# A change to a kernel

A Trainium2 kernel in raw Bass. Each change is traced through the code before it is run; then its result is given, and at the end why.

## The inputs

From the reference program:

~~~python
kernel_name = 'mk_decoder_postln_d4_seqx_r8_1f97e3'
~~~

The reference program's inputs, by name, type and shape:

~~~text
x: float32 [2, 512, 128]
ctx_1024: float32 [2, 154, 128]
itok_BxS2_0_2047: int32 [2, 154]
itok_BxS_0_511: int32 [2, 512]
mask_BxS2_bk0: bool [2, 154]
L0_attn_x_r: float32 [1, 1, 128]
L0_attn_x_w: float32 [1, 1, 128]
L0_attn_x_k: float32 [1, 1, 128]
L0_attn_x_v: float32 [1, 1, 128]
L0_attn_x_a: float32 [1, 1, 128]
L0_attn_x_g: float32 [1, 1, 128]
L0_attn_w0: float32 [1, 1, 128]
L0_attn_w1: float32 [128, 64]
L0_attn_w2: float32 [64, 128]
L0_attn_a0: float32 [1, 1, 128]
L0_attn_a1: float32 [128, 64]
L0_attn_a2: float32 [64, 128]
L0_attn_v0: float32 [1, 1, 128]
L0_attn_v1: float32 [128, 32]
L0_attn_v2: float32 [32, 128]
L0_attn_g1: float32 [128, 128]
L0_attn_g2: float32 [128, 128]
L0_attn_k_k: float32 [1, 1, 128]
L0_attn_k_a: float32 [1, 1, 128]
L0_attn_r_k: float32 [2, 64]
L0_attn_Wr: float32 [128, 128]
L0_attn_Wk: float32 [128, 128]
L0_attn_Wv: float32 [128, 128]
L0_attn_Wo: float32 [128, 128]
L0_attn_ln_w: float32 [128]
L0_attn_ln_b: float32 [128]
L0_xattn_ln_x_g: float32 [128]
L0_xattn_ln_x_b: float32 [128]
L0_xattn_ln_l_g: float32 [128]
L0_xattn_ln_l_b: float32 [128]
L0_xattn_q_gamma: float32 [64]
L0_xattn_k_gamma: float32 [64]
L0_xattn_W_q: float32 [128, 128]
L0_xattn_W_kv: float32 [128, 256]
L0_xattn_W_out: float32 [128, 128]
L0_xattn_b_out: float32 [128]
L0_ffn_router_w: float32 [32, 128]
L0_ffn_router_bias: float32 [32]
L0_ffn_gate_w: float32 [32, 128, 128]
L0_ffn_up_w: float32 [32, 128, 128]
L0_ffn_down_w: float32 [32, 128, 128]
L0_ffn_sgate_w: float32 [512, 128]
L0_ffn_sup_w: float32 [512, 128]
L0_ffn_sdown_w: float32 [128, 512]
L1_attn_w_Q: float32 [128, 128]
L1_attn_w_K: float32 [128, 128]
L1_attn_w_V: float32 [128, 128]
L1_xattn_Wq: float32 [128, 128]
L1_xattn_bq: float32 [128]
L1_xattn_Wk: float32 [128, 128]
L1_xattn_bk: float32 [128]
L1_xattn_Wv: float32 [128, 128]
L1_xattn_bv: float32 [128]
L1_xattn_Wo: float32 [128, 128]
L1_xattn_bo: float32 [128]
L1_ffn_Wqkv: float32 [6, 128, 3072]
L1_ffn_q_scale: float32 [6, 64]
L1_ffn_k_scale: float32 [6, 64]
L1_ffn_Wo: float32 [6, 1024, 128]
L1_ffn_ln_g: float32 [6, 128]
L1_ffn_ln_b: float32 [6, 128]
L1_ffn_W1: float32 [6, 128, 682]
L1_ffn_b1: float32 [6, 682]
L1_ffn_W2: float32 [6, 341, 128]
L1_ffn_b2: float32 [6, 128]
L2_attn_in_proj_weight: float32 [384, 128]
L2_attn_in_proj_bias: float32 [384]
L2_attn_out_w: float32 [128, 128]
L2_attn_out_b: float32 [128]
L2_attn_rel_pe: float32 [129, 8]
L2_xattn_Wq: float32 [128, 128]
L2_xattn_bq: float32 [128]
L2_xattn_Wk: float32 [128, 128]
L2_xattn_bk: float32 [128]
L2_xattn_Wv: float32 [128, 128]
L2_xattn_bv: float32 [128]
L2_xattn_Wo: float32 [128, 128]
L2_xattn_bo: float32 [128]
L2_ffn_W_experts: float32 [8, 128, 128]
L2_ffn_b_experts: float32 [8, 128]
L2_ffn_W_router: float32 [8, 128]
L2_ffn_b_router: float32 [8]
L3_attn_w_qkv: float32 [128, 3072]
L3_attn_w_gates: float32 [128, 16]
L3_attn_w_out: float32 [1024, 128]
L3_xattn_w_kv_comp: float32 [128, 32]
L3_xattn_w_q_down: float32 [128, 48]
L3_xattn_w_q_up: float32 [48, 1024]
L3_xattn_w_q_rope: float32 [48, 1024]
L3_xattn_w_k_up: float32 [32, 1024]
L3_xattn_w_k_rope: float32 [32, 64]
L3_xattn_w_v_up: float32 [32, 1024]
L3_xattn_w_out: float32 [1024, 128]
L3_ffn_proj: float32 [128, 16]
L3_ffn_C1: float32 [16, 64]
L3_ffn_Win1: float32 [129, 64]
L3_ffn_Wout1: float32 [512, 64]
L3_ffn_C2: float32 [16, 64]
L3_ffn_Win2: float32 [513, 64]
L3_ffn_Wout2: float32 [128, 64]
~~~

## The kernel

This version passes the check below. Parts that the changes do not touch are left out, as marked.

~~~python
from contextlib import ExitStack, contextmanager
import numpy as np
import concourse.bass as bass
from concourse import mybir
F32 = mybir.dt.float32
I32 = mybir.dt.int32
ALU = mybir.AluOpType
ACT = mybir.ActivationFunctionType
AX = mybir.AxisListType.X
P = 128
B = 2
S = 512
N = B * S
TILES = N // P
SK = 154
KT = 77
CT = B * SK
BIG = 3.0e37
BLK = 512
NB = N // BLK
LN_EPS = 1e-5
H16, D8 = 16, 8
D64 = 64
INNER = 1024
WC = INNER // P
DEPTH = 6
DI = 341
WIN = 32
REL = 64
EXT = 384
def shape_constants():
# ... lines 32 to 55 left out
    half = np.arange(0, D64, 2, dtype=np.float64)
# ... lines 57 to 87 left out
class Core:
# ... lines 89 to 92 left out
        self.const = {}
# ... lines 94 to 96 left out
    def buffer(self, mem, shape, name="work", dtype=F32):
        self.count += 1
        return mem.enter_context(self.nc.sbuf_tensor(f"{name}_{self.count}", list(shape), dtype))[:]
    def bank(self, i, n=1):
        return self.ps[:, i:i + n, :].rearrange("p b c -> p (b c)")
    @contextmanager
    def stage(self, *names):
# ... lines 104 to 111 left out
                def _(sp):
                    for tag, dst, src in orders:
                        sp.dma_start(dst, src).then_inc(self.fetched[tag][0], 16)
            if stale:
                @block.gpsimd
                def _(pool):
                    for s in stale:
                        pool.sem_clear(s)
# ... lines 120 to 129 left out
            def _(sp):
                for tag in tags:
                    sp.wait_ge(*self.fetched[tag])
# ... lines 133 to 145 left out
        def _(sp):
            for dst, src in pairs[0::2]:
                sp.dma_start(dst, src).then_inc(by_sync, 16)
            sp.wait_ge(by_sync, 16 * len(pairs[0::2]))
        if pairs[1::2]:
            @block.scalar
            def _(act):
                for dst, src in pairs[1::2]:
                    act.dma_start(dst, src).then_inc(by_act, 16)
                act.wait_ge(by_act, 16 * len(pairs[1::2]))
def products(core, jobs, ring=8):
# ... lines 157 to 167 left out
    with core.stage("product_done", "emptied_by_act", "emptied_by_dve") as (block, product_done, emptied_a, emptied_v):
# ... lines 169 to 180 left out
        def _(act):
            for j, (out, terms, func, scale, bias) in enumerate(jobs):
                if by_act[j]:
                    act.wait_ge(product_done, j + 1)
                    nc.scalar.activation(out, spot(j), func or ACT.Identity, scale=scale,
                                         bias=0.0 if bias is None else bias).then_inc(emptied_a, 1)
        @block.vector
        def _(dve):
            for j, (out, terms, func, scale, bias) in enumerate(jobs):
                if not by_act[j]:
                    dve.wait_ge(product_done, j + 1)
                    if bias is None:
                        ins = nc.vector.tensor_scalar(out, spot(j), scale, None, ALU.mult)
                    else:
                        ins = nc.vector.tensor_scalar(out, spot(j), scale, bias, ALU.mult, ALU.add)
                    ins.then_inc(emptied_v, 1)
def transposes(core, jobs, ring=8):
# ... lines 198 to 202 left out
    def whole(j):
        out, ins = jobs[j]
# ... lines 205 to 208 left out
    with core.stage("turned", "copied_by_act", "copied_by_dve") as (block, turned, copied_a, copied_v):
        @block.tensor
        def _(pe):
            for j, (out, ins) in enumerate(jobs):
                if j >= ring:
                    pe.wait_ge(copied_v if j % 2 else copied_a, (j - ring) // 2 + 1)
                for k, a in enumerate(ins):
                    mm = nc.tensor.transpose(spot(j, k), a, core.const["ident"][0:a.shape[0], 0:a.shape[0]])
                mm.then_inc(turned, 1)
        @block.scalar
        def _(act):
            for j in range(0, len(jobs), 2):
                act.wait_ge(turned, j + 1)
                nc.scalar.copy(jobs[j][0], whole(j)).then_inc(copied_a, 1)
        if len(jobs) > 1:
            @block.vector
            def _(dve):
                for j in range(1, len(jobs), 2):
                    dve.wait_ge(turned, j + 1)
                    nc.vector.tensor_copy(jobs[j][0], whole(j)).then_inc(copied_v, 1)
def normalise(core, src, dst, blocks, gain=None, shift=None, terms=None, bias=None, relu_eps=None):
    nc = core.nc
    eps = core.const["cols"][:, 0:1]
    with ExitStack() as mem:
        width = sum(b - a for a, b in blocks)
        centred = core.buffer(mem, [P, width])
        square = core.buffer(mem, [P, width])
        block, projected, summed, mean_done, centred_done, squared, var_done, rooted, dve_step, normed = \
            mem.enter_context(core.stage("projected", "residual_added", "mean_done", "centred", "squared", "var_done",
                                         "std_done", "dve_step", "normed"))
        def cols(t, k):
            a, b = blocks[k]
            return t[:, a:b]
        def own(t, k):
            a = blocks[0][0]
            return t[:, blocks[k][0] - a:blocks[k][1] - a]
        def bank(k, what):
            return core.bank(3 * (k % 2) + what)[:, 0:blocks[k][1] - blocks[k][0]]
        @block.tensor
        def _(pe):
            for k in range(len(blocks)):
                if k >= 2:
# ... lines 251 to 257 stand in the diff
                    pe.wait_ge(summed, k + 1)
                nc.tensor.matmul(bank(k, 1), core.const["mean"][:], cols(src, k), start=True, stop=True).then_inc(mean_done, 1)
            for k in range(len(blocks)):
                pe.wait_ge(squared, k + 1)
                nc.tensor.matmul(bank(k, 2), core.const["mean"][:], own(square, k), start=True, stop=True).then_inc(var_done, 1)
        @block.scalar
        def _(act):
            for k in range(len(blocks)):
                act.wait_ge(centred_done, k + 1)
                nc.scalar.activation(own(square, k), own(centred, k), ACT.Square).then_inc(squared, 1)
            for k in range(len(blocks)):
                act.wait_ge(var_done, k + 1)
                nc.scalar.activation(own(square, k), bank(k, 2), ACT.Sqrt, bias=eps).then_inc(rooted, 1)
        @block.vector
        def _(dve):
            link = chained(dve, dve_step)
            if terms:
                for k in range(len(blocks)):
                    dve.wait_ge(projected, k + 1)
                    if bias is None:
                        nc.vector.tensor_tensor(cols(src, k), bank(k, 0), cols(src, k), ALU.add).then_inc(summed, 1)
                    else:
                        nc.vector.scalar_tensor_tensor(cols(src, k), bank(k, 0), bias, cols(src, k), ALU.add, ALU.add) \
                            .then_inc(summed, 1)
                dve.wait_ge(summed, len(blocks))
            for k in range(len(blocks)):
                dve.wait_ge(mean_done, k + 1)
                nc.vector.tensor_tensor(own(centred, k), cols(src, k), bank(k, 1), ALU.subtract).then_inc(centred_done, 1)
            dve.wait_ge(centred_done, len(blocks))
            for k in range(len(blocks)):
                dve.wait_ge(rooted, k + 1)
                link(nc.vector.reciprocal(own(square, k), own(square, k)))
                ins = nc.vector.tensor_tensor(cols(dst, k), own(centred, k), own(square, k), ALU.mult)
                if gain is not None:
                    link(ins)
                    ins = nc.vector.tensor_scalar(cols(dst, k), cols(dst, k), gain, shift, ALU.mult, ALU.add)
                ins.then_inc(normed, 1)
XBLOCKS = [(0, BLK), (BLK, N)]
def attend(core, units, keytiles, out_width, outs, scale, parts_of=None, nk=None, lead=0, stream=None, scale_of=None):
# ... lines 297 to 299 left out
    G = 2 if 2 * nk <= BLK and 2 * kt * P <= BLK else 1
    groups = [units[i:i + G] for i in range(0, len(units), G)]
    n = len(groups)
    sb = -(-G * nk // BLK)
    tb = -(-G * kt * P // BLK)
    SR, TR = (3, 3) if sb == 1 else (2, 1)
    RING = 3
# ... lines 307 to 317 left out
    with ExitStack() as mem:
        prob = core.buffer(mem, [P, RING, G, lead + nk], "prob")
        turned = core.buffer(mem, [P, RING, G, kt * P], "turned")
# ... lines 321 to 329 left out
        def copied(eng, i):
            eng.wait_ge(copied_a if i % 2 else copied_v, i // 2 + 1)
        def spread(eng, copy, done, i):
# ... lines 333 to 335 left out
            for a, b, m in runs:
                ins = copy(turned[0:m, i % RING, :, P * a:P * b], turned_at(i)[0:m, :, P * a:P * b])
            ins.then_inc(done, 1)
        if stream:
            @block.sync
            def _(sp):
                for t in range(n * G // heads):
                    if t >= 2:
                        sp.wait_ge(max_found, heads // G * (t - 1))
                    for dst, src in stream(t):
                        sp.dma_start(dst, src).then_inc(streamed[t % 2], 16)
# ... lines 347 to 383 left out
        def _(act):
            for i in range(n):
# ... lines 386 to 390 left out
                for g, unit in enumerate(groups[i]):
                    src = masked[:, i % RING, g, :] if parts_of and parts_of(unit) else score(i)[:, g, :]
                    ins = nc.scalar.activation(prob[:, i % RING, g, lead:], src, ACT.Exp, bias=top[:, i % RING, 1, g:g + 1],
                                               scale=scale_of(groups[i])[:, g:g + 1] if scale_of else scale,
                                               accum_out=sums[:, i // per % 2, unit[1] % hb:unit[1] % hb + 1])
                ins.then_inc(probs_ready, 1)
# ... lines 397 to 402 left out
        def _(dve):
# ... lines 404 to 412 left out
            added = 0
# ... lines 414 to 416 left out
            for i in range(n):
# ... lines 418 to 424 left out
                if not (parts_of and parts_of(groups[i][0])):
                    ins = nc.vector.reduce_max(best, score(i), AX)
                else:
                    for g, unit in enumerate(groups[i]):
                        parts = parts_of(unit)
                        for k, (a, b, what) in enumerate(parts):
                            to = best[:, g:g + 1] if len(parts) == 1 else tops[:, k:k + 1]
                            into = masked[:, i % RING, g, a:b]
                            if what.shape[-1] == 1:
                                ins = nc.vector.tensor_scalar(into, score(i)[:, g, a:b], what, -BIG, ALU.add, ALU.max, accum_out=to)
                            else:
                                ins = nc.vector.tensor_tensor_reduce(into, score(i)[:, g, a:b], what, 1.0, -BIG, ALU.add, ALU.max, to)
                            if len(parts) > 1:
                                ins.then_inc(parts_added, 1)
                                added += 1
                        if len(parts) > 1:
                            dve.wait_ge(parts_added, added)
                            ins = nc.vector.reduce_max(best[:, g:g + 1], tops[:, 0:len(parts)], AX)
                ins.then_inc(max_found, 1)
                dve.wait_ge(max_found, i + 1)
                if scale_of:
                    ins = nc.vector.scalar_tensor_tensor(top[:, i % RING, 1, :], best, -1.0, scale_of(groups[i]), ALU.mult, ALU.mult)
                else:
                    ins = nc.vector.tensor_scalar(top[:, i % RING, 1, :], best, -scale, None, ALU.mult)
                ins.then_inc(max_negated, 1)
                if i >= ahead and (i - ahead) % 2 == 0:
                    spread(dve, nc.vector.tensor_copy, copied_v, i - ahead)
                if i >= per + ahead and (i - ahead) % per == 0:
                    finish((i - ahead) // per - 1)
            for i in range(n - ahead, n):
                if i % 2 == 0:
# ... lines 456 to 461 stand in the diff
    m = W.shape[1]
    return [plain(outT[0:m, a:min(a + BLK, n)], [(W[:], srcT[0:W.shape[0], a:min(a + BLK, n)])], func, scale, bias)
            for a in range(0, n, BLK)]
def l0_attn(core):
    nc, io = core.nc, core.io
    x = core.xT
    with ExitStack() as mem:
        sb = lambda shape, name="work": core.buffer(mem, shape, name)
        mix = sb([P, 6])
        vec = sb([P, 7])
        W = {n: sb([P, P]) for n in ("Wr", "Wk", "Wv", "Wo", "g1", "g2")}
# ... lines 473 to 480 left out
        xm = [sb([P, N]) for _ in range(6)]
        xr, xw, xk, xv, xa, xg = xm
        with core.stage("shifted", "dve_step") as (block, shifted, dve_step):
            @block.vector
            def _(dve):
                link = chained(dve, dve_step)
                v = xg[:].rearrange("p (b s) -> p b s", b=B)
                xx = x[:].rearrange("p (b s) -> p b s", b=B)
                nc.vector.tensor_scalar(v[:, :, 0:1], xx[:, :, 0:1], -1.0, None, ALU.mult).then_inc(shifted, 1)
                nc.vector.tensor_tensor(v[:, :, 1:S], xx[:, :, 0:S - 1], xx[:, :, 1:S], ALU.subtract).then_inc(shifted, 1)
                dve.wait_ge(shifted, 2)
                for i in range(6):
                    link(nc.vector.scalar_tensor_tensor(xm[i][:], xg[:], mix[:, i:i + 1], x[:], ALU.mult, ALU.add))
# ... lines 494 to 508 left out
        with core.stage("dve_step", "kk_squared", "norms_done", "rooted", "decay_ready", "act_step") as \
# ... lines 510 to 541 left out
            def _(pe):
                pe.wait_ge(kk_squared, 1)
                for n in range(NB):
                    nc.tensor.matmul(core.bank(n), hd[:], sq[:, BLK * n:BLK * n + BLK], start=True, stop=True) \
                        .then_inc(norms_done, 1)
            @block.scalar
            def _(act):
                for n in range(NB):
# ... lines 550 to 552 left out
                    nc.scalar.activation(sq[:, BLK * n:BLK * n + BLK], core.bank(n), ACT.Sqrt).then_inc(rooted, 1)
# ... lines 554 to 564 left out
        G = 16
# ... lines 566 to 573 left out
        with core.stage("cross_done", "cross_masked", "ones_set") as (block, cross_done, cross_masked, ones_set):
# ... lines 575 to 585 left out
            def _(dve):
                for i in range(16):
                    _, _, dst, mask = pairs[i // 4]
                    dve.wait_ge(cross_done, i + 1)
                    nc.vector.tensor_tensor(four(dst, i % 4), bank4(i % 8), row4(mask[:]), ALU.mult).then_inc(cross_masked, 1)
                for g in range(4):
                    nc.vector.tensor_copy(four(M_, g), row4(core.const["ident"][:])).then_inc(ones_set, 1)
                    nc.vector.tensor_copy(four(Y_, g), row4(core.const["ident"][:])).then_inc(ones_set, 1)
# ... lines 594 to 616 left out
            def _(act):
                for s in range(4 * LV):
                    act.wait_ge(lm_done, s + 1)
                    if s >= 4:
                        act.wait_ge(grown, s - 3)
                    nc.scalar.copy(four(T_, s % 4), bank4(s % 2)).then_inc(lm_copied, 1)
# ... lines 623 to 640 left out
        CH = S // P
        with core.stage("state_ready", "w_done", "w_copied", "sa_done", "sa_copied", "step_done", "y_copied", "dve_step") as \
# ... lines 643 to 645 left out
            hp = lambda i: slice(D64 * (i // 2), D64 * (i // 2) + D64)
# ... lines 647 to 676 left out
            def _(dve):
# ... lines 678 to 683 left out
                for c in range(CH):
# ... lines 685 to 689 left out
                    if c + 1 < CH:
# ... lines 691 to 694 left out
                        for b in range(B):
                            ins = nc.vector.tensor_scalar(state[:, b, :], state[:, b, :], comb[:, CH * b + c:CH * b + c + 1],
# ... lines 697 to 728 left out
            def _(act):
                act.wait_ge(var_ready, 1)
                nc.scalar.activation(var[:], var[:], ACT.Sqrt, bias=core.const["cols"][:, 1:2]).then_inc(rooted, 1)
        turn_tokens(core, xr, y)
        normalise(core, x, x, XBLOCKS, terms=[(W["Wo"][:], xr)])
def head_norm(core, a, width, gain, scale, floor):
    nc = core.nc
    blocks = [(c, min(c + BLK, width)) for c in range(0, width, BLK)]
# ... lines 737 to 750 left out
            def _(pe):
                for k, (c0, c1) in enumerate(blocks):
                    pe.wait_ge(squared, k + 1)
                    nc.tensor.matmul(core.bank(k)[:, 0:c1 - c0], core.const["head64"][:], sq[:, c0:c1], start=True, stop=True) \
                        .then_inc(summed, 1)
            @block.scalar
            def _(act):
                for k, (c0, c1) in enumerate(blocks):
                    act.wait_ge(summed, k + 1)
                    nc.scalar.activation(sq[:, c0:c1], core.bank(k)[:, 0:c1 - c0], ACT.Sqrt, scale=scale).then_inc(rooted, 1)
# ... lines 761 to 763 left out
PAIRED = [4 * q + i for q in range(4) for i in (0, 2, 1, 3)]
def l0_xattn(core):
    nc, io = core.nc, core.io
    L = lambda n: io["L0_xattn_" + n]
    NK = S + SK
    with ExitStack() as mem:
        sb = lambda shape, name="work": core.buffer(mem, shape, name)
        Wq, Wkv, Wo = sb([P, P], "Wq"), sb([P, 2 * P], "Wkv"), sb([P, P], "Wo")
# ... lines 772 to 776 left out
        xn, cn, qT, kT = sb([P, N]), sb([P, CT]), sb([P, N], "qT"), sb([P, B, NK], "kT")
# ... lines 778 to 792 left out
            def _(dve):
                link = chained(dve, dve_step)
                link(nc.vector.memset(mask[:, :, 0:S], 0.0))
                link(nc.vector.tensor_scalar(mask[:, :, S:NK], seen, BIG, -BIG, ALU.mult, ALU.add))
        units = []
        for t in range(TILES):
            for h in range(2):
                hp, b = slice(D64 * h, D64 * h + D64), t // 4
# ... lines 801 to 806 left out
        normalise(core, core.xT, core.xT, XBLOCKS, terms=[(Wo, xn)], bias=vec[:, 6:7])
# ... lines 808 to 837 left out
            def _(act):
                act.wait_ge(shifted, 1)
                nc.scalar.activation(logits, logits, ACT.Exp).then_inc(exp_done, 1)
def l0_ffn(core):
# ... lines 842 to 844 left out
    with ExitStack() as mem:
        sb = lambda shape, name="work": core.buffer(mem, shape, name)
# ... lines 847 to 858 left out
            def _(pe):
                for t in range(TILES):
                    mm = nc.tensor.matmul(core.bank(0)[:, E * t:E * t + E], x[:, P * t:P * t + P], router, start=True, stop=True)
                mm.then_inc(logits_done, 1)
            @block.vector
            def _(dve):
                dve.wait_ge(logits_done, 1)
                nc.vector.tensor_tensor(logits, core.bank(0)[:, 0:E * TILES].rearrange("p (t e) -> p t e", e=E),
                                        rbias.unsqueeze(1).broadcast_to([P, TILES, E]), ALU.add).then_inc(logits_out, 1)
# ... lines 868 to 872 left out
        cols = lambda i: slice(BLK * (i % 2), BLK * (i % 2) + BLK)
        with core.stage("inner_done", "silu_done", "hidden_ready", "down_done", "dve_step") as \
                (block, inner_done, silu_done, hidden_ready, down_done, dve_step):
            @block.tensor
            def _(pe):
                def inner(i):
# ... lines 879 to 898 left out
            def _(act):
                for i in range(U):
                    act.wait_ge(inner_done, i + 1)
                    if i >= 2:
                        act.wait_ge(hidden_ready, i - 1)
                    nc.scalar.activation(act_out[:, i % 2, :], core.bank(i % 2), ACT.Silu).then_inc(silu_done, 1)
            @block.vector
            def _(dve):
                link = chained(dve, dve_step)
                for i in range(U):
# ... lines 909 to 911 left out
                    ins = nc.vector.tensor_tensor(hidden[:, i % 2, :], core.bank(2 + i % 2), act_out[:, i % 2, :], ALU.mult)
                    if i < R:
                        link(ins)
                        ins = nc.vector.tensor_tensor(hidden[:, i % 2, :], core.bank(4 + i % 2), hidden[:, i % 2, :], ALU.mult)
                    ins.then_inc(hidden_ready, 1)
# ... lines 917 to 920 left out
def expand_heads(core, dst, src, width):
    nc = core.nc
    with core.stage("spread_dve", "spread_pool") as (block, by_dve, by_pool):
        @block.vector
        def _(dve):
            for h in range(H16):
                nc.vector.tensor_scalar(dst[:, h, :], src, core.const["headmask"][:, h:h + 1], None, ALU.mult).then_inc(by_dve, 1)
            dve.wait_ge(by_dve, H16)
def narrow_attention(core, qT, kTs, v, o_tok, keytiles, scale, width, parts_of=None, stream=None):
    with ExitStack() as mem:
        K = [core.buffer(mem, [P, H16, width], "k_heads") for _ in range(B)]
        for b in range(B):
            expand_heads(core, K[b], kTs[b], width)
        units = [(t, h, [(0, qT[:, P * t:P * t + P], K[t // 4][:, h, :], True, True)],
# ... lines 935 to 938 left out
def l1_attn(core):
    io = core.io
    with ExitStack() as mem:
        sb = lambda shape, name="work": core.buffer(mem, shape, name)
        W = {n: sb([P, P], n) for n in ("w_Q", "w_K", "w_V")}
# ... lines 944 to 948 left out
        narrow_attention(core, qT, [kT[:, S * b:S * b + S] for b in range(B)], [[v[:, 4 * b + i, :] for i in range(4)] for b in range(B)],
                         o, SELF_KEYS, D8 ** -0.5, S)
        turn_tokens(core, qT, o)
        normalise(core, core.xT, core.xT, XBLOCKS, terms=[(core.const["ident"], qT)])
def narrow_cross(core, layer, causal):
    io = core.io
    with ExitStack() as mem:
        sb = lambda shape, name="work": core.buffer(mem, shape, name)
        W = {n: sb([P, P], n) for n in ("Wq", "Wk", "Wv", "Wo")}
# ... lines 958 to 961 left out
        qT, kT, v, o = sb([P, N], "qT"), sb([P, CT], "kT"), sb([KT, 4, P], "v"), sb([P, TILES, P], "o")
        products(core, by_block(qT, W["Wq"], core.xT, None, 1.0, vec[:, 0:1]) + by_block(kT, W["Wk"], core.ctx, None, 1.0, vec[:, 1:2], CT)
                 + [plain(v[:, i, :], [(core.ctx[:, KT * i:KT * i + KT], W["Wv"])]) for i in range(4)])
        with core.stage("bias_added") as (block, bias_added):
            @block.vector
            def _(dve):
                core.nc.vector.tensor_tensor(v, v, bv[0:KT].unsqueeze(1).broadcast_to([KT, 4, P]), ALU.add).then_inc(bias_added, 1)
        parts_of = (lambda u: [(0, SK, core.const["xcausal"][:, u[0] % 4, :])] if u[0] % 4 < 2 else []) if causal else None
        narrow_attention(core, qT, [kT[:, SK * b:SK * b + SK] for b in range(B)], [[v[:, 2 * b + i, :] for i in range(2)] for b in range(B)],
                         o, XKEYS, D8 ** -0.5, SK, parts_of)
        turn_tokens(core, qT, o)
        normalise(core, core.xT, core.xT, XBLOCKS, terms=[(W["Wo"], qT)], bias=vec[:, 2:3])
def l1_xattn(core):
    narrow_cross(core, "L1_xattn_", True)
def l2_xattn(core):
    narrow_cross(core, "L2_xattn_", False)
def add_projection(core, dst, terms, bias=None):
    nc = core.nc
    with core.stage("projected", "added") as (block, projected, added):
        @block.tensor
# ... lines 982 to 988 stand in the diff
            for n in range(NB):
                d = dst[:, BLK * n:BLK * n + BLK]
                dve.wait_ge(projected, n + 1)
                if bias is None:
                    nc.vector.tensor_tensor(d, core.bank(n), d, ALU.add).then_inc(added, 1)
                else:
                    nc.vector.scalar_tensor_tensor(d, core.bank(n), bias, d, ALU.add, ALU.add).then_inc(added, 1)
def shift_tokens(core, dst, src):
    nc = core.nc
    with core.stage("shifted", "copied") as (block, shifted, copied):
        @block.vector
        def _(dve):
            d, s = (a[D64:P].rearrange("p (b s) -> p b s", b=B) for a in (dst, src))
            nc.vector.memset(d[:, :, 0:1], 0.0).then_inc(shifted, 1)
            nc.vector.tensor_copy(d[:, :, 1:S], s[:, :, 0:S - 1]).then_inc(shifted, 1)
        @block.scalar
        def _(act):
            nc.scalar.copy(dst[0:D64], src[0:D64]).then_inc(copied, 1)
def rotate(core, units):
    nc = core.nc
    with ExitStack() as mem:
        cosed, sined = core.buffer(mem, [P, 2, BLK], "cosed"), core.buffer(mem, [P, 2, BLK], "sined")
        w = lambda u: units[u][0].shape[-1]
        with core.stage("norm_spread", "scaled", "turned", "cos_taken", "sin_taken", "rotated") as \
                (block, norm_spread, scaled, turned, cos_taken, sin_taken, rotated):
            @block.tensor
            def _(pe):
                def spread(u):
                    if units[u][3]:
# ... lines 1018 to 1022 left out
                for u in range(len(units)):
                    if u + 1 < len(units):
                        spread(u + 1)
                    if units[u][3]:
# ... lines 1027 to 1029 left out
                    nc.tensor.matmul(core.bank(2 + u % 2)[:, 0:w(u)], core.const["rot"], units[u][0], start=True, stop=True).then_inc(turned, 1)
            @block.vector
            def _(dve):
                for u, (a, cos, sin, norm) in enumerate(units):
# ... lines 1034 to 1036 left out
                    dve.wait_ge(turned, u + 1)
                    if u >= 2:
                        dve.wait_ge(rotated, u - 1)
                    nc.vector.tensor_tensor(sined[:, u % 2, 0:w(u)], core.bank(2 + u % 2)[:, 0:w(u)], sin, ALU.mult).then_inc(sin_taken, 1)
            @block.gpsimd
            def _(pool):
                for u, (a, cos, sin, norm) in enumerate(units):
                    pool.wait_ge(turned, u + 1)
                    nc.gpsimd.tensor_tensor(cosed[:, u % 2, 0:w(u)], a, cos, ALU.mult).then_inc(cos_taken, 1)
                    pool.wait_ge(cos_taken, u + 1)
                    pool.wait_ge(sin_taken, u + 1)
                    nc.gpsimd.tensor_tensor(a, cosed[:, u % 2, 0:w(u)], sined[:, u % 2, 0:w(u)], ALU.add).then_inc(rotated, 1)
                pool.wait_ge(rotated, len(units))
def local_projections(core, Wqkv, gains, xs, q, k, v, lengths):
    nc = core.nc
    work = [(t, kind) for t in range(TILES) for kind in (0, 1, 2)]
# ... lines 1053 to 1059 stand in the diff
        made = lambda u: core.bank(2 * (u % 2), 2)
        back = lambda s: core.bank(4 + 2 * (s % 2), 2)
        by_head = lambda a: a.rearrange("p (h d) -> p h d", h=H16)
        @block.tensor
        def _(pe):
            def project(u):
                t, kind = work[u]
                if u >= 2:
                    t2, kind2 = work[u - 2]
# ... lines 1069 to 1072 left out
                for half in range(2):
                    mm = nc.tensor.matmul(made(u)[:, BLK * half:BLK * half + BLK], xs[:, P * t:P * t + P],
                                          Wqkv[:, INNER * kind + BLK * half:INNER * kind + BLK * half + BLK], start=True, stop=True)
                mm.then_inc(projected, 1)
            def turn(s):
                if s % 2:
                    pe.wait_ge(scaled, s // 2 + 1)
                else:
                    pe.wait_ge(added, s + 1)
# ... lines 1082 to 1088 stand in the diff
                t, kind = work[u]
                if t >= 1 and kind >= 1:
                    turn(2 * t - 3 + kind)
            turn(2 * TILES - 2)
            turn(2 * TILES - 1)
        @block.scalar
        def _(act):
            def copy_back(s):
# ... lines 1097 to 1106 stand in the diff
                    nc.scalar.copy(v[:, t, :], made(u)).then_inc(values_out, 1)
                else:
                    s = 2 * t + kind
                    if s >= 2:
                        act.wait_ge(summed, s - 1)
                    nc.scalar.activation(square[:, kind, :], made(u), ACT.Square).then_inc(squared, 1)
                if kind == 2:
                    act.wait_ge(summed, 2 * t + 2)
                    nc.scalar.activation(lengths[:, 1, t, :], lengths[:, 1, t, :], ACT.Sqrt).then_inc(rooted, 1)
# ... lines 1116 to 1120 left out
            nc.scalar.activation(lengths[:, 0], lengths[:, 0], ACT.Sqrt).then_inc(rooted, 1)
# ... lines 1122 to 1125 left out
        def _(dve):
            for side in range(2):
                nc.vector.tensor_tensor(table[:, side], core.const["xpos"][:, side],
                                        gains[:, side].unsqueeze(1).broadcast_to([P, 4, 2, D64]), ALU.mult).then_inc(tables_ready, 1)
            dve.wait_ge(tables_ready, 2)
            def invert_keys(t):
                dve.wait_ge(rooted, t + 1)
                one = lengths[:, 1, t, :]
                nc.vector.tensor_scalar(one, one, 1e-12, None, ALU.max).then_inc(floored, 1)
                dve.wait_ge(floored, t + 1)
                nc.vector.reciprocal(one, one).then_inc(inverted, 1)
            for u, (t, kind) in enumerate(work):
                if kind == 2:
                    continue
                s = 2 * t + kind
# ... lines 1141 to 1151 stand in the diff
                nc.vector.reduce_sum(lengths[:, kind, t, :], by_head(square[:, kind, :]), AX).then_inc(summed, 1)
                if kind == 0 and t >= 1:
                    invert_keys(t - 1)
            invert_keys(TILES - 1)
            dve.wait_ge(rooted, TILES + 1)
            all_q = lengths[:, 0]
            nc.vector.tensor_scalar(all_q, all_q, 1e-12, None, ALU.max).then_inc(floored, 1)
            dve.wait_ge(floored, TILES + 1)
            nc.vector.reciprocal(all_q, all_q).then_inc(inverted, 1)
            dve.wait_ge(inverted, TILES + 1)
            nc.vector.tensor_scalar(all_q, all_q, 8.0, None, ALU.mult).then_inc(floored, 1)
        @block.gpsimd
        def _(pool):
# ... lines 1165 to 1175 stand in the diff
def l1_ffn(core):
    nc, io = core.nc, core.io
    x = core.xT
    D = lambda n: io["L1_ffn_" + n]
    with ExitStack() as mem:
        sb = lambda shape, name="work": core.buffer(mem, shape, name)
# ... lines 1182 to 1223 stand in the diff
                    @block.tensor
                    def _(pe):
                        for s, (j, m, n) in enumerate(parts):
                            if s >= 2:
                                pe.wait_ge(gated, s - 1)
                            for half in range(2):
                                mm = nc.tensor.matmul(core.bank(2 * (s % 2) + half)[0:m], W1[:, DI * half + P * j:DI * half + P * j + m],
                                                      xn[:, BLK * n:BLK * n + BLK], start=True, stop=True)
                            mm.then_inc(inner_done, 1)
                    @block.scalar
                    def _(act):
                        for s, (j, m, n) in enumerate(parts):
                            act.wait_ge(inner_done, s + 1)
                            if s >= 2:
                                act.wait_ge(gated, s - 1)
                            nc.scalar.activation(gelu[0:m, s % 2, :], core.bank(2 * (s % 2) + 1)[0:m], ACT.Gelu,
                                                 bias=vec[0:m, 6 + j:7 + j]).then_inc(gelu_done, 1)
                    @block.vector
                    def _(dve):
                        for s, (j, m, n) in enumerate(parts):
                            dve.wait_ge(gelu_done, s + 1)
                            nc.vector.scalar_tensor_tensor(prod[0:m, j, BLK * n:BLK * n + BLK], core.bank(2 * (s % 2))[0:m],
                                                           vec[0:m, 3 + j:4 + j], gelu[0:m, s % 2, :], ALU.add, ALU.mult).then_inc(gated, 1)
                add_projection(core, x, [(W2[0:m, j, :], prod[0:m, j, :]) for j, m in ((0, P), (1, P), (2, DI - 2 * P))], vec[:, 2:3])
            core.settle()
        normalise(core, x, x, XBLOCKS, terms=[(core.const["ident"], start)])
def l2_attn(core):
# ... lines 1251 to 1253 left out
    with ExitStack() as mem:
        sb = lambda shape, name="work": core.buffer(mem, shape, name)
        W, Wo, vec, bv, rel = sb([P, 3 * P], "Wqkv"), sb([P, P], "Wo"), sb([P, 3], "vec"), sb([P, P], "bv"), sb([P, EXT], "rel")
# ... lines 1257 to 1266 left out
            def _(dve):
                link = chained(dve, dve_step)
                link(nc.vector.tensor_tensor(v, v, bv.unsqueeze(1).broadcast_to([P, TILES, P]), ALU.add))
                link(nc.vector.tensor_scalar(qT, qT, float(1.0 / np.sqrt(D8)), None, ALU.mult))
        with ExitStack() as inner:
# ... lines 1272 to 1274 left out
            with core.stage("bias_done", "out_by_act", "out_by_dve", "stored_even", "stored_odd", "edges_kept") as \
# ... lines 1276 to 1289 left out
                def _(act):
                    for u in range(0, TILES * H16, 2):
                        t, h = u // H16, u % H16
                        act.wait_ge(bias_done, u + 1)
                        if h == 0 and t >= 2:
                            act.wait_ge(stored[t % 2], 16 * (t // 2))
                            act.wait_ge(kept, t - 1)
                        nc.scalar.copy(rows[:, t % 2, h, :], core.bank(u % 8)[:, 0:EXT]).then_inc(by_act, 1)
                @block.vector
                def _(dve):
                    for u in range(1, TILES * H16, 2):
# ... lines 1301 to 1306 left out
                        if h == H16 - 1:
                            dve.wait_ge(by_act, H16 // 2 * (t + 1))
                            dve.wait_ge(by_dve, H16 // 2 * (t + 1))
                            nc.vector.tensor_copy(edges[:, t, :, :], rows[:, t % 2, :, 0:EXT - 1:EXT - 2]).then_inc(kept, 1)
                @block.sync
                def _(sp):
                    for t in range(TILES):
                        sp.wait_ge(by_act, H16 // 2 * (t + 1))
                        sp.wait_ge(by_dve, H16 // 2 * (t + 1))
                        sp.dma_start(scratch.ap()[t].rearrange("(p c) -> p c", p=P), rows[:, t % 2].rearrange("p h c -> p (h c)")) \
                            .then_inc(stored[t % 2], 16)
                    for one in stored:
                        sp.wait_ge(one, 8 * TILES)
# ... lines 1320 to 1336 left out
        normalise(core, core.xT, core.xT, XBLOCKS, terms=[(Wo, qT)], bias=vec[:, 2:3])
def l2_ffn(core):
# ... lines 1339 to 1341 left out
    with ExitStack() as mem:
        sb = lambda shape, name="work": core.buffer(mem, shape, name)
# ... lines 1344 to 1350 left out
            def _(pe):
                for t in range(TILES):
                    mm = nc.tensor.matmul(core.bank(0)[:, E * t:E * t + E], x[:, P * t:P * t + P], router, start=True, stop=True)
                mm.then_inc(logits_done, 1)
            @block.vector
            def _(dve):
                dve.wait_ge(logits_done, 1)
                nc.vector.tensor_tensor(logits, core.bank(0)[:, 0:E * TILES].rearrange("p (t e) -> p t e", e=E),
                                        rbias.unsqueeze(1).broadcast_to([P, TILES, E]), ALU.add).then_inc(logits_out, 1)
# ... lines 1360 to 1362 left out
        cols = lambda i: slice(BLK * (i % 2), BLK * (i % 2) + BLK)
# ... lines 1364 to 1392 left out
def l3_attn(core):
# ... lines 1394 to 1396 left out
    with ExitStack() as mem:
        sb = lambda shape, name="work": core.buffer(mem, shape, name)
        W, Wg, Wo = sb([P, 3 * INNER], "Wqkv"), sb([P, H16], "Wg"), sb([P, WC, P], "Wo")
# ... lines 1400 to 1404 left out
        with ExitStack() as inner:
# ... lines 1406 to 1408 left out
                def _(dve):
                    nc.vector.memset(v[:, :, :, D64:D64 + 1], 1.0).then_inc(ones_set, 1)
# ... lines 1411 to 1420 left out
            with core.stage("scores_ready", "tanh_done", "exp_done", "masked", "values_done", "inverted", "head_out") as \
                    (block, scores_ready, tanh_done, exp_done, masked, values_done, inverted, head_out):
                @block.tensor
                def _(pe):
                    def scores(u):
                        b, h = u // H16, u % H16
                        hp, c = slice(D64 * (h % 2), D64 * (h % 2) + D64), h // 2
# ... lines 1428 to 1483 left out
        normalise(core, x, x, XBLOCKS, terms=[(Wo[:, c, :], q[:, c, :]) for c in range(WC)])
def l3_xattn(core):
# ... lines 1486 to 1489 left out
    with ExitStack() as mem:
        sb = lambda shape, name="work": core.buffer(mem, shape, name)
        W = {n: sb(list(io["L3_xattn_" + n].shape), n) for n in ("w_kv_comp", "w_q_down", "w_q_up", "w_q_rope", "w_k_up", "w_k_rope", "w_v_up", "w_out")}
# ... lines 1493 to 1521 left out
        units = []
        for t in range(TILES):
            for h in PAIRED:
                c, hp, b = h // 2, slice(D64 * (h % 2), D64 * (h % 2) + D64), t // 4
# ... lines 1526 to 1530 left out
        normalise(core, x, x, XBLOCKS, terms=[(W["w_out"][:, c, :], qn[:, c, :]) for c in range(WC)])
def l3_ffn(core):
# ... lines 1533 to 1535 left out
    with ExitStack() as mem:
        sb = lambda shape, name="work": core.buffer(mem, shape, name)
        F = lambda n: io["L3_ffn_" + n]
        names = {"proj": [P, E], "C": [E, 2, R], "Win1": [P, R], "Wout1": [R, O], "Win2": [P, 4, R], "Wout2": [R, P], "bias": [R, 2]}
        W = {n: sb(s, n) for n, s in names.items()}
# ... lines 1541 to 1591 left out
            def _(act):
                act.wait_ge(var_ready, 1)
                nc.scalar.activation(m, m, ACT.Sqrt, bias=core.const["cols"][:, 0:1]).then_inc(std_done, 1)
                act.wait_ge(delta_ready, 1)
                nc.scalar.activation(t1, t1, ACT.Sqrt).then_inc(root_done, 1)
# ... lines 1597 to 1603 left out
                def _(dve):
                    nc.vector.tensor_tensor(a, a, g[:, i, :], ALU.mult).then_inc(done, 1)
        gated(z1, 0)
        products(core, [j for c in range(4) for j in by_block(h[:, c, :], W["Wout1"][:, P * c:P * c + P], z1, ACT.Gelu)])
# ... lines 1608 to 1610 left out
        normalise(core, x, x, XBLOCKS, terms=[(W["Wout2"], z2)])
# ... lines 1612 to 1614 left out
    core = Core(nc, io)
    with ExitStack() as mem:
        sb = lambda shape, name="work": core.buffer(mem, shape, name)
        core.xT = sb([P, N])
        core.ctx = sb([P, CT])
# ... lines 1620 to 1633 left out
        core.consts = consts
# ... lines 1635 to 1640 left out
                def _(sp):
                    sp.dma_start(io["out"].rearrange("b (t p) f -> p (b t) f", p=P), y[:]).then_inc(stored, 16)
                    sp.wait_ge(stored, 16)
# ... lines 1644 to 1713 left out
~~~

## The check

Each version is built for the chip and then run in the instruction-level simulator with its race detector on. The run must end, and the outputs must be finite and agree with the reference within bounds. A version can fail by a data race, a semaphore race, a deadlock, NaN or inf, wrong values, a read of memory that it has not written, or a refusal by the build. The simulator fills memory that was never written with NaN and refuses most reads of bytes that still belong to an earlier tile.

## Change 1, to the kernel above

~~~diff
--- before.py
+++ after.py
@@ -251,7 +251,7 @@
                     pe.wait_ge(normed, k - 1)
                 if terms:
                     for i, (lhsT, rhs) in enumerate(terms):
-                        mm = nc.tensor.matmul(bank(k, 0), lhsT, cols(rhs, k), start=(i == 0), stop=(i == len(terms) - 1))
+                        mm = nc.tensor.matmul(bank(k, 0), lhsT, columns(rhs, *blocks[k]), start=(i == 0), stop=(i == len(terms) - 1))
                     mm.then_inc(projected, 1)
             for k in range(len(blocks)):
                 if terms:
@@ -456,6 +456,8 @@
                     spread(dve, nc.vector.tensor_copy, copied_v, i)
             for k in range((n - 1 - ahead) // per, n // per):
                 finish(k)
+def columns(a, lo, hi):
+    return a[:, lo:hi] if len(a.shape) == 2 else a[:, lo // P:hi // P, :]
 def plain(out, terms, func=None, scale=1.0, bias=None):
     return out, terms, func, scale, bias
 def by_block(outT, W, srcT, func=None, scale=1.0, bias=None, n=N):
@@ -982,7 +984,7 @@
         def _(pe):
             for n in range(NB):
                 for i, (lhsT, rhs) in enumerate(terms):
-                    mm = nc.tensor.matmul(core.bank(n), lhsT, rhs[:, BLK * n:BLK * n + BLK], start=(i == 0), stop=(i == len(terms) - 1))
+                    mm = nc.tensor.matmul(core.bank(n), lhsT, columns(rhs, BLK * n, BLK * n + BLK), start=(i == 0), stop=(i == len(terms) - 1))
                 mm.then_inc(projected, 1)
         @block.vector
         def _(dve):
@@ -1053,7 +1055,7 @@
     with ExitStack() as mem:
         sb = lambda shape, name: core.buffer(mem, shape, name)
         table = sb([P, 2, 4, 2, D64], "table")
-        square, cosed, sined = sb([P, 2, INNER], "square"), sb([P, 4, INNER], "cosed"), sb([P, 2, INNER], "sined")
+        square, cosed, sined = sb([P, 2, INNER], "square"), sb([P, 3, INNER], "cosed"), sb([P, 2, INNER], "sined")
         block, tables_ready, projected, squared, rotated, summed, floored, rooted, inverted, added, scaled, turned, copied, values_out = mem.enter_context(
             core.stage("tables_ready", "projected", "squared", "rotated", "summed", "floored", "rooted", "lengths_inverted", "added", "keys_scaled", "turned",
                        "turned_copied", "values_copied"))
@@ -1082,7 +1084,7 @@
                 if s >= 2:
                     pe.wait_ge(copied, s - 1)
                 for c in range(WC):
-                    mm = nc.tensor.transpose(back(s)[:, P * c:P * c + P], cosed[:, s % 4, P * c:P * c + P], core.const["ident"])
+                    mm = nc.tensor.transpose(back(s)[:, P * c:P * c + P], cosed[:, s % 3, P * c:P * c + P], core.const["ident"])
                 mm.then_inc(turned, 1)
             for u in range(len(work)):
                 project(u)
@@ -1097,10 +1099,13 @@
                 t, side = s // 2, s % 2
                 act.wait_ge(turned, s + 1)
                 if side == 0:
-                    dst = q[:, :, P * t:P * t + P]
-                else:
-                    dst = k[:, :, t // 4, WIN + P * (t % 4):WIN + P * (t % 4) + P]
-                nc.scalar.copy(dst, back(s).rearrange("p (c q) -> p c q", c=WC)).then_inc(copied, 1)
+                    nc.scalar.copy(q[:, t].rearrange("p c q -> p (c q)"), back(s)).then_inc(copied, 1)
+                    return
+                for odd in range(2):
+                    half = slice(D64 * odd, D64 * odd + D64)
+                    ins = nc.scalar.copy(k[half, odd::2, t // 4, WIN + P * (t % 4):WIN + P * (t % 4) + P],
+                                         back(s)[half].rearrange("p (c q) -> p c q", c=WC))
+                ins.then_inc(copied, 1)
             for u, (t, kind) in enumerate(work):
                 act.wait_ge(projected, u + 1)
                 if kind == 2:
@@ -1141,11 +1146,11 @@
                 dve.wait_ge(squared, s + 1)
                 if s >= 2:
                     dve.wait_ge(added, s - 1)
-                if s >= 4:
-                    dve.wait_ge(turned, s - 3)
+                if s >= 3:
+                    dve.wait_ge(turned, s - 2)
                 a = by_head(made(u))
                 tab = lambda i, lo, hi: table[:, kind, t % 4, i, lo:hi].unsqueeze(1).broadcast_to([P, H16, hi - lo])
-                nc.vector.tensor_tensor(by_head(cosed[:, s % 4, :]), a, tab(0, 0, D64), ALU.mult)
+                nc.vector.tensor_tensor(by_head(cosed[:, s % 3, :]), a, tab(0, 0, D64), ALU.mult)
                 sines = by_head(sined[:, kind, :])
                 nc.vector.tensor_tensor(sines[:, :, 0:32], a[:, :, 32:64], tab(1, 0, 32), ALU.mult)
                 nc.vector.tensor_tensor(sines[:, :, 32:64], a[:, :, 0:32], tab(1, 32, 64), ALU.mult).then_inc(rotated, 1)
@@ -1165,11 +1170,11 @@
             def scale_keys(t):
                 pool.wait_ge(added, 2 * t + 2)
                 pool.wait_ge(inverted, t + 1)
-                keys = by_head(cosed[:, (2 * t + 1) % 4, :])
+                keys = by_head(cosed[:, (2 * t + 1) % 3, :])
                 nc.gpsimd.tensor_tensor(keys, keys, lengths[:, 1, t, :].unsqueeze(2).broadcast_to([P, H16, D64]), ALU.mult).then_inc(scaled, 1)
             for s in range(2 * TILES):
                 pool.wait_ge(rotated, s + 1)
-                nc.gpsimd.tensor_tensor(cosed[:, s % 4, :], cosed[:, s % 4, :], sined[:, s % 2, :], ALU.add).then_inc(added, 1)
+                nc.gpsimd.tensor_tensor(cosed[:, s % 3, :], cosed[:, s % 3, :], sined[:, s % 2, :], ALU.add).then_inc(added, 1)
                 if s >= 2 and s % 2 == 0:
                     scale_keys(s // 2 - 1)
             scale_keys(TILES - 1)
@@ -1182,42 +1187,43 @@
         start = sb([P, N], "start")
         Wqkv, Wo, W1, W2, vec = sb([P, 3 * INNER], "Wqkv"), sb([P, WC, P], "Wo"), sb([P, 2 * DI], "W1"), sb([P, 3, P], "W2"), sb([P, 9], "vec")
         gains = sb([P, 2, 2, D64], "gains")
+        k = sb([P, H16, B, WIN + S], "keys")
         load(core, core.consts(mem, "xpos", "band"))
-        with core.stage("copied") as (block, copied):
-            @block.vector
-            def _(dve):
-                nc.vector.tensor_copy(start, x).then_inc(copied, 1)
-        xs = sb([P, N], "shifted")
+        with core.stage("copied", "cleared") as (block, copied, cleared):
+            @block.vector
+            def _(dve):
+                nc.vector.memset(k[:, 0:H16 // 2], 0.0).then_inc(cleared, 1)
+            @block.gpsimd
+            def _(pool):
+                nc.gpsimd.memset(k[:, H16 // 2:], 0.0).then_inc(cleared, 1)
+            @block.scalar
+            def _(act):
+                nc.scalar.copy(start, x).then_inc(copied, 1)
         core.settle()
         with nc.Fori(0, DEPTH) as i:
             load(core, [(Wqkv, D("Wqkv")[i]), (Wo, D("Wo")[i]), (W1, D("W1")[i]), (W2, D("W2")[i]), (vec, D("vec")[i]),
                         (gains, D("gains")[i].unsqueeze(0).broadcast_to([P, 2, 2, D64]))])
-            shift_tokens(core, xs, x)
             with ExitStack() as inner:
                 ib = lambda shape, name: core.buffer(inner, shape, name)
-                q, k, v = ib([P, WC, N], "q"), ib([P, WC, B, WIN + S], "k"), ib([P, TILES, INNER], "v")
-                with core.stage("cleared") as (block, cleared):
-                    @block.vector
-                    def _(dve):
-                        nc.vector.memset(k[:, :, :, 0:WIN], 0.0).then_inc(cleared, 1)
-                lengths = ib([P, 2, TILES, H16], "lengths")
-                local_projections(core, Wqkv, gains, xs, q, k, v, lengths)
-                o = ib([P, TILES, INNER], "o")
+                q, v, lengths = ib([P, TILES, WC, P], "q"), ib([P, TILES, INNER], "v"), ib([P, 2, TILES, H16], "lengths")
+                with ExitStack() as early:
+                    xs = core.buffer(early, [P, N], "shifted")
+                    shift_tokens(core, xs, x)
+                    local_projections(core, Wqkv, gains, xs, q, k, v, lengths)
                 units = []
                 for t in range(TILES):
-                    for h in PAIRED:
-                        b, j, c, hp = t // 4, t % 4, h // 2, slice(D64 * (h % 2), D64 * (h % 2) + D64)
+                    for h in range(H16):
+                        b, j = t // 4, t % 4
                         own, before = v[:, t, D64 * h:D64 * h + D64], v[:, max(t - 1, 0), D64 * h:D64 * h + D64]
-                        units.append((t, h, [(0, q[hp, c, P * t:P * t + P], k[hp, c, b, P * j:P * j + P + WIN], True, True)], [before, own]))
-                attend(core, units, [(0, P), (P, P)], D64, lambda t: o[:, t, :], 1.0,
+                        units.append((t, h, [(0, q[:, t, h // 2, :], k[:, h, b, P * j:P * j + P + WIN], True, True)], [before, own]))
+                attend(core, units, [(0, P), (P, P)], D64, lambda t: q[:, t].rearrange("p c q -> p (c q)"), 1.0,
                        lambda u: [(0, P + WIN, core.const["band"][:, min(u[0] % 4, 1), :])], nk=P + WIN, lead=P - WIN,
-                       scale_of=lambda g: lengths[:, 0, g[0][0], g[0][1]:g[-1][1] + 1:2])
-                transposes(core, [(q[:, c, P * t:P * t + 4 * P], [o[:, t + i, P * c:P * c + P] for i in range(4)])
-                                  for c in range(WC) for t in (0, 4)])
-                add_projection(core, x, [(Wo[:, c, :], q[:, c, :]) for c in range(WC)])
-            shift_tokens(core, xs, x)
+                       scale_of=lambda g: lengths[:, 0, g[0][0], g[0][1]:g[-1][1] + 1])
+                transposes(core, [(q[:, t, c:c + 4, :], [q[:, t, c + i, :] for i in range(4)]) for t in range(TILES) for c in (0, 4)])
+                add_projection(core, x, [(Wo[:, c, :], q[:, :, c, :]) for c in range(WC)])
             with ExitStack() as inner:
-                xn, gelu, prod = (core.buffer(inner, s, n) for s, n in (([P, N], "xn"), ([P, 2, BLK], "gelu"), ([P, 3, N], "prod")))
+                xs, xn, gelu, prod = (core.buffer(inner, s, n) for s, n in (([P, N], "shifted"), ([P, N], "xn"), ([P, 2, BLK], "gelu"), ([P, 3, N], "prod")))
+                shift_tokens(core, xs, x)
                 normalise(core, xs, xn, XBLOCKS, vec[:, 0:1], vec[:, 1:2])
                 parts = [(j, min(P, DI - P * j), n) for j in range(3) for n in range(NB)]
                 with core.stage("inner_done", "gelu_done", "gated") as (block, inner_done, gelu_done, gated):
~~~

### Trace

1. The diff, hunk by hunk.
   - `normalise` and `add_projection`: the moving operand goes through the new `columns`.
   - `columns` itself: a 2-D slice, or blocks of 128 on dim 1 of a 3-D view.
   - `local_projections`: `cosed` goes from 4 slots to 3, with index `s % 3` on PE, DVE and Pool; the DVE wait becomes `turned >= s - 2` from `s >= 3`.
   - `copy_back`: q goes to `q[:, t]`; keys go in two half-partition copies into a per-head `k`.
   - `l1_ffn`: `k` `[P, 16, 2, 544]` lives outside the loop and is zeroed once. `start` is copied on ACT. `xs` gets two short scopes, `o` is gone, heads run in order, attention output overwrites `q`, and transposes are in place.

2. `columns`. For 2-D operands, `columns(rhs, *blocks[k])` gives `a[:, lo:hi]`, the same slice as before. For `q[:, :, c, :]`, shape `[P, 8, 128]`, block n=1 gives lo=512, hi=1024, hence `[:, 4:8, :]`: `[P, 4, 128]`, 512 tokens with step 1024 between tiles. Dim 0 remains the partition and 512 moving columns fit one bank. The output is `core.bank(n)`, flat `[P, 512]`. Element counts agree; whether the builder wants equal rank is not shown.

3. `cosed` with 3 slots: can DVE overwrite a slot still in use? Slot s is written by DVE, added into by Pool, scaled by Pool if odd, and read by PE in `turn(s)`. The next writer is s+3, which waits `turned >= s + 1`, so `turn(s)` is complete. `turn` itself waits `added >= s + 1` for even s and `scaled >= s // 2 + 1` for odd s. With s=0: trip 3 waits `turned >= 1`. With s=1: trip 4 waits 2, and `turn(1)` waited `scaled >= 1`. Last: s=15 waits 13, so `turn(12)` is done, and 12 % 3 = 15 % 3 = 0. All indices, `scale_keys`'s `(2 * t + 1) % 3` included, match. No overwrite.

4. Does the tighter wait deadlock? PE issues `turn(2t-2)` after `project(3t+1)` and `turn(2t-1)` after `project(3t+2)`.
   - DVE s=3 (t=1, kind 1) needs `turn(0)`. It already needs `projected` for u=4, so PE is past `project(4)`; `turn(0)` needs `added >= 1`, long met.
   - DVE s=4 (t=2, kind 0) needs `turn(1)`, issued at u=5. That needs `scaled >= 1`: `scale_keys(0)` runs on Pool after adding s=2, and `inverted >= 1` comes from `invert_keys(0)` at the end of DVE's s=2 trip. Both precede s=4. `project(5)` reuses the banks of u=3, consumed by s=2.
   - Middle, s=9 (t=4): needs `turn(8-2=6)`, which needs `added >= 7` and `copied >= 5`, i.e. `copy_back(4)`.
   
   The order of `copy_back` inside ACT's loop is left out. If it mirrors PE's order, `copy_back(4)` comes at u=10, before `square` of u=13 that s=9 needs anyway. No cycle appears in the printed lines.

5. Key copies. For odd=1: `k[64:128, 1::2, b, ...]` is 8 heads by 128, and the source `back(s)[64:128]` viewed `(c q)` is 8 by 128. Partitions match, 64 is a quadrant start, and ACT may read PSUM. Head 2c+odd receives chunk c's half, as `q[:, t, h // 2, :]` expects. Only the second copy carries `copied`; the ACT queue is strict FIFO by the Trainium skill's PSUM page, and `spread` and the `rotated` chain likewise signal on the last of several instructions.

6. Is the untouched half of each head's `k` written? `k[:, 0:8]` is zeroed by DVE and `k[:, 8:]` by Pool, in SBUF, before `core.settle()` and the loop. Inside the loop only the owning half and columns from WIN on are rewritten. The first 32 columns and the opposite half stay zero through all six iterations. A 128-row contraction thus equals the old 64-row one. The memset once inside the loop served the same WIN columns. Both memsets carry `cleared`; the stage's exit is not shown, but settle and later stages stand between them and ACT's writes.

7. Attention writing into `q`. Could `finish` overwrite queries still to be read? Heads h read chunk h // 2 and write columns 64h to 64h+63 of the same tile, which lie in that same chunk. With width 64, eight heads fill 512 columns: heads 0-7 read chunks 0-3 and write chunks 0-3; heads 8-15 use 4-7. `finish` for a block follows its value matmuls, which follow its scores on PE. Tile t+1 has its own slice. Reads precede writes.

8. Head order. Groups are now (0,1), (2,3), and so on. `lengths[:, 0, t, h:h+2]` has two columns, matching `scale_of(...)[:, g:g + 1]`; `unit[1] % hb` works for consecutive heads. The old pairing kept both heads on one row half; a full-height contraction no longer needs it.

9. In-place transposes. Job j reads four chunks of `q[:, t]` and the copy into those same chunks waits `turned >= j + 1`. No other job reads them. The output is `[P, 4, 128]`; `whole(j)` consults `out`, but its shaping lines are left out.

10. Space in bytes, widest point inside `local_projections`. xT 4096 and ctx 1232 give 5328. The weights are 4096+12288+4096+2728+1536+36+1024 = 25804. `k` is 69632. xpos 4096 and band 1280, by their uses, give 5376. q 32768, v 32768 and lengths 1024 give 66560. xs 4096, table 4096, square 8192, cosed 12288 and sined 8192 give 36864. The total is 209564 against about 208 KiB, leaving about 3,200 for the resident constants. ident and mean take 1024; with cols and head64 the need is about 1.6 KB. Which constants are resident is left out. Four `cosed` slots would give 213660, over the limit, so the third slot count is what makes room. During attention the early buffers are gone, and prob and turned need 12288 together.

11. Scope moves. `xs` in `early` is read only by `project`; its bytes are reused by `attend` in a later stage. The second `xs` is filled by `shift_tokens` before `normalise` reads it. `start` on ACT is an exact fp32 copy with `x` stable.

12. Weighing: no ordering or value fault was found. The riskiest access is the output written over `q`, closed by each block's values following its own scores on PE. What remains is the build: a tight space total and two 3-D operands against lines not printed. A pass is the forecast, with a refusal as the likeliest alternative.

Verdict before the run: it passes the check (chance of passing: 77 in 100).

### Result

The version failed with a semaphore race.

~~~text
SemaphoreRace: Pool (I-9804) clears semaphore 169:cleared_202 from 2 to 0 but is not ordered after these increments of it, which may then land after it:
  Pool (I-9779) (incremented it to 2)
~~~

## Trying a fix

The message says that Pool's clear I-9804, which takes `cleared_202` from 2 to 0, is not ordered after Pool's own increment I-9779, the one that reached 2. That semaphore belongs to the new `core.stage("copied", "cleared")`: DVE's memset of `k[:, 0:H16 // 2]` adds one and Pool's memset of `k[:, H16 // 2:]` adds the other. `stage` issues `pool.sem_clear(s)` on Pool too, and no printed line waits for `cleared`. Being later in Pool's queue does not make the clear follow the memset's completion. The added line `nc.gpsimd.memset(k[:, H16 // 2:], 0.0).then_inc(cleared, 1)` set it off. Pool needs a wait there, as `rotate` ends with `pool.wait_ge(rotated, len(units))`. The count must be 2, since DVE's increment alone could satisfy 1.

~~~diff
--- before.py
+++ after.py
@@ -1197,4 +1197,5 @@
             def _(pool):
                 nc.gpsimd.memset(k[:, H16 // 2:], 0.0).then_inc(cleared, 1)
+                pool.wait_ge(cleared, 2)
             @block.scalar
             def _(act):
~~~

With `pool.wait_ge(cleared, 2)` after its memset, Pool passes only when both increments have landed, so its later clear follows both. DVE's memset waits for nothing in this block, so the count reaches 2 and no cycle arises. No buffer changes size. The remaining risk is a second fault behind this one, in the attention output written over `q`, the in-place transposes or the two-part key copies. Their printed ordering looks sound, so a pass is likelier. Chance of passing: 82 in 100.

The patched version passed the check.

The pass confirms that Pool's wait orders the clear after Pool's memset; the patched version was not run on a chip. The patch cures the fault and gives up Pool's freedom to leave the block before its own memset ends. The try says "`stage` issues `pool.sem_clear(s)`", but the lines that show which method holds that line are left out, so this guesses at them; that Pool does the clear is in the message. No other printed Pool block shows the slip.

## Why change 1 failed

The deciding rule comes from the message: a clear must be ordered after every increment of the use that it ends, and program order on Pool does not supply that. The Trainium skill's PSUM page agrees: an increment belongs to its instruction's completion, while the sequencer waits only for earlier instructions to be dispatched. Before the change this stage had one increment, by DVE, and none by Pool.

A chip has the same hazard: an increment landing after the clear would leave the semaphore nonzero for its next use. Whether it would land so late was not run; the stage exit is partly unprinted.

The trace in hindsight. Step 6 stopped short: "Both memsets carry `cleared`; the stage's exit is not shown, but settle and later stages stand between them and ACT's writes." It saw two increments and never asked whether Pool's own is ordered before the clear. It asked only about the bytes of `k`.

The printed code gave the warning. `pool.sem_clear(s)` runs on Pool, and the last increments of the printed Pool blocks that pass are waited for: `rotate` ends with `pool.wait_ge(rotated, len(units))`, and in `local_projections` PE waits for Pool's last `scaled` with `pe.wait_ge(scaled, s // 2 + 1)`. Stages with an unwaited DVE increment, such as the old `copied` one, do pass, so the printed sign is a Pool increment that nothing waits for, followed by a clear on Pool.

Step 12's "no ordering or value fault was found" follows from that omission, and an ordering fault was there; its "What remains is the build" is false for the same reason. The build did produce a program, so step 10's space total was no obstacle.

To carry over. When a change adds an increment to a semaphore that is cleared later, check that the increment is ordered before the clear, as by a wait. On the engine that does the clearing, queue order alone does not order a completion increment before a semaphore operation.
